# A change to a kernel

A Trainium2 kernel in raw Bass. Each change is traced through the code before it is run; then its result is given, and at the end why.

## The inputs

From the reference program:

~~~python
kernel_name = 'mk_flamingo_gated_d1_seqx_r4_d9bd2f'
~~~

The reference program's inputs, by name, type and shape:

~~~text
x: float32 [4, 1024, 256]
ctx_768: float32 [4, 154, 192]
g_xattn: float32 [1]
g_ffn: float32 [1]
L0_xattn_Wq: float32 [256, 1024]
L0_xattn_Wk: float32 [192, 1024]
L0_xattn_Wv: float32 [192, 1024]
L0_xattn_Wo: float32 [1024, 256]
L0_xattn_bo: float32 [256]
L0_ffn_up: float32 [8, 512, 256]
L0_ffn_gate: float32 [8, 512, 256]
L0_ffn_down: float32 [8, 256, 512]
L0_ffn_router: float32 [8, 256]
L0_ffn_w_up_s: float32 [512, 256]
L0_ffn_w_gate_s: float32 [512, 256]
L0_ffn_w_down_s: float32 [256, 512]
~~~

## The kernel

This version passes the check below. Parts that the changes do not touch are left out, as marked.

~~~python
from contextlib import ExitStack
import concourse.bass as bass
from concourse import mybir
P = 128
ALU = mybir.AluOpType
ACT = mybir.ActivationFunctionType
F32 = mybir.dt.float32
F32R = mybir.dt.float32r
I32 = mybir.dt.int32
BF16 = mybir.dt.bfloat16
AX_X = mybir.AxisListType.X
EPS = 1e-5
TILES = 4
BLK = TILES * P
def first(n):
    return isinstance(n, int) and n == 0
def attention(nc, x, ctxT, g_xattn, Wq, Wk, Wv, Wo, bo, x1_dram, xn2_dram):
    B, Nq, D = x.shape
# ... lines 19 to 23 left out
    NC = D // P
    KP = DC // 2
    PK = 2 * KEYS
    NB = B * Nq // BLK
# ... lines 28 to 31 left out
    with ExitStack() as ctx:
        def sb(name, shape, dt=F32):
            return ctx.enter_context(nc.sbuf_tensor(name, shape, dt))
        def sem(name):
            return ctx.enter_context(nc.semaphore(name))
# ... lines 37 to 51 left out
        xT = [sb(f"xT_{s}", [P, NC, BLK], F32R) for s in ("hi", "lo")]
# ... lines 53 to 55 left out
        tg = sb("tg", [P, 1])
# ... lines 57 to 62 left out
        ps = ctx.enter_context(nc.psum_tensor("ps", [P, 8, 512], F32))
# ... lines 64 to 73 left out
        w_in = [sem(f"w{i}_in") for i in range(5)]
        ident0 = sem("ident0"); ident_done = sem("ident_done"); zeroed = sem("zeroed")
        w_hi = sem("w_hi"); w_lo = sem("w_lo")
        gate_in = sem("gate_in"); tg_done = sem("tg_done"); tbo_done = sem("tbo_done")
        cx_in = sem("cx_in"); cx_hi = sem("cx_hi"); cx_lo = sem("cx_lo")
        kv_done = sem("kv_done"); kv_hi = sem("kv_hi"); kv_lo = sem("kv_lo")
        x_in = sem("x_in"); ln1 = sem("ln1"); xn_done = sem("xn_done"); xb_done = sem("xb_done")
        xt_done = sem("xt_done"); xt_hi = sem("xt_hi"); xt_lo = sem("xt_lo")
        q_done = sem("q_done"); q_hi = sem("q_hi"); q_lo = sem("q_lo")
        s_done = sem("s_done"); max_done = sem("max_done"); exp_done = sem("exp_done")
        rden_done = sem("rden_done"); p_done = sem("p_done")
        t_done = sem("t_done"); pt_hi = sem("pt_hi"); pt_lo = sem("pt_lo")
        pv_done = sem("pv_done"); o_hi = sem("o_hi"); o_lo = sem("o_lo")
        wo_done = sem("wo_done"); x1_done = sem("x1_done"); ln2 = sem("ln2"); xn2_done = sem("xn2_done")
        x1_out = sem("x1_out"); xn2_out = sem("xn2_out")
        chain = sem("chain"); pool_go = sem("pool_go"); dve_go = sem("dve_go")
        xb = x.rearrange("b (k t p) c -> (b k) p t c", t=TILES, p=P)
        x1b = x1_dram.rearrange("(n t p) c -> n p t c", t=TILES, p=P)
        xn2b = xn2_dram.rearrange("(n t p) c -> n p t c", t=TILES, p=P)
# ... lines 93 to 95 left out
        def _(sp):
            def load_ctx(b):
                sp.wait_ge(cx_lo, b + 1)
                sp.dma_start(cx_raw[:, :, 0:KEYS], cxb[b]).then_inc(cx_in, 16)
                sp.dma_start(cx_raw[:, :, KEYS:KEYS + MID], cxb[b, :, :, KA:KEYS]).then_inc(cx_in, 16)
                sp.dma_start(cx_raw[:, :, KEYS + MID:KEYS + P], cxb[b, :, :, 0:MID]).then_inc(cx_in, 16)
            def load_weight(i):
                w, _, p, m, stage = WEIGHTS[i]
                sp.dma_start(stage[0:p].rearrange("p (k n) -> p k n", k=m),
                             w.rearrange("(k p) n -> p k n", p=p)).then_inc(w_in[i], 16)
            sp.sem_inc(cx_lo, 1)
            load_weight(0)
            load_ctx(0)
            sp.dma_start(xw[:, 0], xb[0]).then_inc(x_in, 16)
            sp.dma_start(gate[:, :], g_xattn.rearrange("(a b) -> a b", a=1).broadcast_to([P, 1])).then_inc(gate_in, 16)
            sp.dma_start(tbo[:, :], bo.rearrange("(a b) -> a b", a=1).broadcast_to([P, D])).then_inc(gate_in, 16)
            load_weight(1)
            for i, before in ((2, 1), (3, 2), (4, 4)):
                sp.wait_ge(w_lo, before)
                load_weight(i)
            sp.wait_ge(w_lo, 5)
            def block_io(n, k, more):
                if more:
                    sp.wait_ge(x1_out, 16 * n + 1)
                    sp.dma_start(xw[:, 1 - k], xb[n + 1]).then_inc(x_in, 16)
                sp.wait_ge(x1_done, 4 * n + 8)
                sp.dma_start(x1b[n], xw[:, k]).then_inc(x1_out, 16)
                sp.wait_ge(xn2_done, n + 2)
                sp.dma_start(xn2b[n], xn).then_inc(xn2_out, 16)
            sp.sem_inc(x1_out, 1)
# ... lines 126 to 131 left out
            sp.wait_ge(x1_out, 16 * NB + 1)
            sp.wait_ge(xn2_out, 16 * NB + 1)
        @block.gpsimd
        def _(pool):
            pool.sem_inc(xn2_out, 1)
            pool.sem_inc(xn_done, 1)
            pool.sem_inc(xn2_done, 1)
            pool.memset(ident[:, :], 0.0).then_inc(ident0, 1)
            pool.wait_ge(ident0, 1)
            pool.affine_select(out=ident[:, :], in_=ident[:, :], compare_op=ALU.not_equal, fill=1.0,
                               base=0, pattern=[[-1, P]], channel_multiplier=1).then_inc(ident_done, 1)
# ... lines 143 to 145 left out
            def apply_ln1(n, k):
                pool.wait_ge(ln1, n + 1)
                pool.wait_ge(xn2_out, 16 * (n - 1) + 1 if not first(n) else 1)
                pool.sem_inc(pool_go, 1)
                for t in range(TILES):
                    pool.tensor_scalar(xn[:, t, :], xw[:, k, t, :], sc[0][:, 3, t:t + 1], sc[0][:, 4, t:t + 1],
                                       ALU.mult, ALU.add).then_inc(xn_done, 1)
            def add_bias(n, k):
                pool.wait_ge(xn_done, 4 * n + 5)
                pool.tensor_tensor(xw[:, k], xw[:, k], tbo[:, :].unsqueeze(1).broadcast_to([P, TILES, D]),
                                   ALU.add).then_inc(xb_done, 1)
            def apply_ln2(n, k, last):
# ... lines 158 to 160 left out
                pool.sem_inc(pool_go, 1)
# ... lines 162 to 165 left out
            def normalise(n, p):
                pool.wait_ge(rden_done, 8 * n + p + 1)
                pool.tensor_tensor(prob[:, p % 3].rearrange("p t (h k) -> p (t h) k", h=2),
                                   prob[:, p % 3].rearrange("p t (h k) -> p (t h) k", h=2),
                                   rden[:, p % 3].rearrange("p t h -> p (t h)").unsqueeze(2)
                                   .broadcast_to([P, 2 * TILES, KEYS]), ALU.mult).then_inc(p_done, 1)
# ... lines 172 to 178 left out
            def blk(n, k, last):
                for p in range(3, PAIRS):
                    normalise(n, p)
                    if p == 5 and not last:
                        apply_ln1(n + 1, 1 - k)
                    if p == 6 and not last:
                        add_bias(n + 1, 1 - k)
                if not last:
                    for p in range(3):
                        normalise(n + 1, p)
                apply_ln2(n, k, last)
# ... lines 190 to 195 left out
        def _(act):
            act.sem_inc(exp_done, 4)
            def weight_high(i):
                _, w, p, m, stage = WEIGHTS[i]
                act.wait_ge(w_in[i], 16)
                act.copy(w[0][:, :, :].rearrange("p k n -> p (k n)"), stage[0:p]).then_inc(w_hi, 1)
            def xt_high(n, c):
                act.wait_ge(xt_done, 2 * n + c + 1)
                act.copy(xT[0][:, c, :], ps[:, BQ, :]).then_inc(xt_hi, 1)
            def q_high(n, p):
                act.wait_ge(q_done, 8 * n + p + 1)
                act.copy(qT[0][:, p % 4, :], ps[:, BQ, :]).then_inc(q_hi, 1)
# ... lines 208 to 216 left out
            def pt_high(n, p, c):
                act.wait_ge(t_done, 3 * (8 * n + p) + c + 5)
                act.copy(pT[0][0:CH[c][1], c, :], ps[0:CH[c][1], BT + (3 * p + c) % 2, :]).then_inc(pt_hi, 1)
            def o_high(n, p):
                act.wait_ge(pv_done, 8 * n + p + 1)
                act.copy(oT[0][:, p, :], ps[:, BV, :]).then_inc(o_hi, 1)
            def cx_high(b):
                act.wait_ge(kv_done, 8 * b + 1)
                act.wait_ge(cx_in, 48 * b + 48)
                act.copy(cx[0][:, :, :], cx_raw[:, :, :]).then_inc(cx_hi, 1)
# ... lines 227 to 233 left out
            def v_high(b, j):
                r, c = V_PARTS[j]
                act.wait_ge(kv_done, 8 * b + j + 6)
                act.copy(vst[0][r, :, c], ps[r, BT + j, :].rearrange("p (a d) -> p a d", d=DH)).then_inc(kv_hi, 1)
# ... lines 238 to 270 left out
            def blk(n, b, k, last):
                for p in range(2, PAIRS):
                    step(n, b, k, p, last)
                if last:
                    o_high(n, 7)
                    return
                exps(n + 1, 0, 3)
                o_high(n, 7)
                exps(n + 1, 1, 0)
                q_high(n + 1, 2)
                exps(n + 1, 1, 1)
                q_high(n + 1, 3)
                exps(n + 1, 1, 2)
                if k == 1:
                    for j in range(4):
                        v_high(b + 1, j)
                for p in range(2):
                    step(n + 1, b + k, 1 - k, p, False)
# ... lines 289 to 291 left out
            act.activation(tg[:, :], gate[:, :], ACT.Tanh).then_inc(tg_done, 1)
# ... lines 293 to 318 left out
        def _(dve):
            def low(out, src, hi, done):
                dve.tensor_tensor(out, src, hi.bitcast(F32), ALU.subtract).then_inc(done, 1)
            dve.sem_inc(x1_done, 4)
            dve.sem_inc(o_lo, 1)
            dve.sem_inc(pt_lo, 2)
            def weight_low(i):
                _, w, p, m, stage = WEIGHTS[i]
                dve.wait_ge(w_hi, i + 1)
                low(w[1][:, :, :].rearrange("p k n -> p (k n)"), stage[0:p],
                    w[0][:, :, :].rearrange("p k n -> p (k n)"), w_lo)
# ... lines 330 to 332 left out
            def scale_link(which, base, i, done):
                v, m, s = mv[which][:, :, 1], mv[which][:, :, 0], sc[which]
                dve.wait_ge(chain, base + i + 1)
                step_, kind = divmod(i - 3, 3)
                if i == 0:
                    dve.sem_inc(dve_go, 1)
# ... lines 339 to 409 left out
            def residual(n, k, t):
# ... lines 411 to 413 left out
                dve.scalar_tensor_tensor(xw[:, k, t, :], ps[:, BT + t, 0:D], tg[:, 0:1], xw[:, k, t, :],
                                         ALU.mult, ALU.add).then_inc(x1_done, 1)
# ... lines 416 to 469 left out
            def blk(n, b, k, last):
                for p in range(2, PAIRS):
                    step(n, b, k, p, last)
                if last:
                    o_low(n, 7)
                    for t in range(TILES):
                        residual(n, k, t)
                    dve.sem_inc(chain, STAT)
                    for t in range(TILES):
                        x1_stats(n, k, t)
                    for i in range(LINKS):
                        x1_link(n, i)
                    return
                maxima(n + 1, 1, 0)
                recip(n + 1, 0)
                o_low(n, 7)
                q_low(n + 1, 2)
                residual(n, k, 0)
                maxima(n + 1, 1, 1)
                q_low(n + 1, 3)
                residual(n, k, 1)
                maxima(n + 1, 1, 2)
                residual(n, k, 2)
                maxima(n + 1, 1, 3)
                residual(n, k, 3)
                if k == 1:
                    for j in range(4):
                        v_low(b + 1, j)
                for p in range(2):
                    step(n + 1, b + k, 1 - k, p, False)
# ... lines 500 to 505 left out
            dve.sem_inc(chain, STAT)
            dve.wait_ge(tg_done, 1)
            dve.tensor_scalar(tbo[:, :], tbo[:, :], tg[:, 0:1], None, ALU.mult).then_inc(tbo_done, 1)
# ... lines 509 to 535 left out
        def _(pe):
# ... lines 537 to 557 left out
            def project_q(n, b, k, p):
# ... lines 559 to 566 left out
                mm3(ps[:, BQ, :], [(cut(wq, ALLP, c, slice(p * P, (p + 1) * P)), cut(xT, ALLP, c, ALLP))
                                   for c in range(NC)], True, True).then_inc(q_done, 1)
# ... lines 569 to 668 left out
            def blk(n, b, k, last):
                nxt = (n + 1, b + k, 1 - k)
                for p in range(2, PAIRS):
                    step(n, b, k, p, last)
                values(n, b, k, 7, 1)
                if not last:
                    scores(*nxt, 1, 0)
                values(n, b, k, 7, 2)
                if not last:
                    project_q(*nxt, 2)
                out_proj(n, 0, last)
                for t in range(1, TILES):
                    if not last:
                        scores(*nxt, 1, t)
                    if t == 1 and not last:
                        project_q(*nxt, 3)
                    out_proj(n, t, last)
                if last:
                    return
                if k == 1:
                    for j in range(4):
                        project_v(b + 1, j, n)
                for p in range(2):
                    step(*nxt, p, False)
            pe.sem_inc(kv_done, 1)
            pe.sem_inc(t_done, 4)
# ... lines 695 to 713 left out
            with pe.Fori(0, B - 1) as b:
                blk(2 * b, b, 0, False)
                blk(2 * b + 1, b, 1, False)
            blk(NB - 2, B - 1, 0, False)
            blk(NB - 1, B - 1, 1, True)
def feed_forward(nc, comb, x1_dram, g_ffn, gateT, upT, downT, routerT, gate_sT, up_sT, down_sT, out):
    T, D2 = comb.shape
    D = D2 // 2
    E, _, H = gateT.shape
    NC, HC = D // P, H // P
    NT = T // P
    NB = T // BLK
    ST = NT + E - 1
    SC = ST + 3
    EW = 3 * H * NC
    OOB = float(2 * T)
    assert HC * D == NC * H and NC == 2 and NT * E <= 256 and SC % 2 == 0
    with ExitStack() as outer:
        W = outer.enter_context(nc.sbuf_tensor("W", [P, E * EW], F32))
        Wv = W[:, :].rearrange("p (e w) -> p e w", e=E)
        ident = outer.enter_context(nc.sbuf_tensor("ident2", [P, P], F32))
        tg = outer.enter_context(nc.sbuf_tensor("tg2", [P, 1], F32))
        slot_token = outer.enter_context(nc.sbuf_tensor("slot_token", [P, SC], I32))
        tile_expert = outer.enter_context(nc.sbuf_tensor("tile_expert", [P, SC], I32))
        shared_and_route(nc, comb, x1_dram, g_ffn, gateT, upT, downT, routerT, gate_sT, up_sT, down_sT,
                         Wv, ident, tg, slot_token, tile_expert, OOB)
        routed_experts(nc, comb, W, ident, tg, slot_token, tile_expert, out, E, EW, H, T, ST)
def shared_and_route(nc, comb, x1_dram, g_ffn, gateT, upT, downT, routerT, gate_sT, up_sT, down_sT,
                     Wv, ident, tg, slot_token, tile_expert, OOB):
    T, D = comb.shape[0], comb.shape[1] // 2
    E, _, H = gateT.shape
    NC, HC, NT, NB = D // P, H // P, T // P, T // BLK
    SC = slot_token.shape[1]
    with ExitStack() as ctx:
        def sb(name, shape, dt=F32):
            return ctx.enter_context(nc.sbuf_tensor(name, shape, dt))
        def sem(name):
            return ctx.enter_context(nc.semaphore(name))
        xT = sb("xT_all", [P, NC, T])
        wg = [sb(f"wg_{s}", [P, NC, H], F32R) for s in ("hi", "lo")]
        wu = [sb(f"wu_{s}", [P, NC, H], F32R) for s in ("hi", "lo")]
        wd = [sb(f"wd_{s}", [P, HC, D], F32R) for s in ("hi", "lo")]
        xs = [sb(f"xs_{s}", [P, 2, NC, BLK], F32R) for s in ("hi", "lo")]
# ... lines 757 to 765 stand in the diff
        stage = Wv[:, E - 1, :]
        rT = sb("rT", [P, NC, E])
        rTs = [sb(f"rT_{s}", [P, NC, E], F32R) for s in ("hi", "lo")]
        gate = sb("gate2", [P, 1])
        before = sb("before", [P, P], BF16)
        ones = sb("ones", [P, P], BF16)
        count = sb("count", [P, P])
        upto = sb("upto", [P, E, E])
        token1 = sb("token1", [P, 1])
        desc = sb("desc", [P, E])
        c128 = sb("c128", [P, NT])
# ... lines 777 to 785 stand in the diff
        first = sb("first", [P, E])
        slot = sb("slot", [P, NT])
        sloti = sb("sloti", [P, 3, NT], I32)
        slotf = sb("slotf", [P, 2, NT])
# ... lines 790 to 800 stand in the diff
        h_hi = sem("h_hi"); h_lo = sem("h_lo"); y_done = sem("y_done"); base_done = sem("base_done")
        x1_in = [sem(f"x1_in{k}") for k in range(2)]; base_out = [sem(f"base_out{k}") for k in range(2)]; go = sem("go2"); routed = sem("routed")
        xn2b = comb[:, 0:D].rearrange("(n t p) c -> n p t c", t=TILES, p=P)
# ... lines 804 to 815 stand in the diff
            with sp.Fori(0, NB // 2 - 1) as i:
                for k in range(2):
                    sp.wait_ge(xt_ps, 4 * i + 2 * k + 2)
                    sp.dma_start(xl[:, k], xn2b[2 * i + k + 2]).then_inc(xl_in[k], 16)
            def base_io(i, k, more):
                sp.wait_ge(base_done, 8 * i + 4 * k + 8)
                sp.dma_start(baseb[2 * i + k], base[:, k]).then_inc(base_out[k], 16)
# ... lines 823 to 831 stand in the diff
            for k in range(2):
                base_io(NB // 2 - 1, k, False)
            for k in range(2):
# ... lines 835 to 841 stand in the diff
            pool.memset(upto[:, :, :], 1.0).then_inc(go, 1)
            pool.memset(ones[:, :], 1.0).then_inc(consts, 1)
            pool.memset(onehot[:, :, :], 0.0).then_inc(consts, 1)
            pool.iota(count[:, :], pattern=[[1, P]], base=0, channel_multiplier=0,
                      allow_small_or_imprecise_dtypes=True).then_inc(consts, 1)
            pool.iota(token1[:, :], pattern=[[0, 1]], base=1, channel_multiplier=1,
                      allow_small_or_imprecise_dtypes=True).then_inc(consts, 1)
            pool.wait_ge(go, 3)
            pool.affine_select(out=ident[:, :], in_=ident[:, :], compare_op=ALU.not_equal, fill=1.0,
                               base=0, pattern=[[-1, P]], channel_multiplier=1).then_inc(consts, 1)
            pool.affine_select(out=before[:, :], in_=before[:, :], compare_op=ALU.is_gt, fill=0.0,
# ... lines 853 to 873 stand in the diff
                                   ALU.subtract).then_inc(h_lo, 1)
            with pool.Fori(0, NB) as n:
                for j in range(HC):
                    h_low(n, j)
            pool.wait_ge(w_in, 16 * 3 * E)
        @block.scalar
# ... lines 880 to 895 stand in the diff
                act.wait_ge(gu_done, 4 * n + j + 1)
                act.activation(sg[:, j % 2, :], ps[:, 2 * (j % 2), :], ACT.Silu).then_inc(silu_done, 1)
# ... lines 898 to 907 stand in the diff
            def blk(n, k, last):
                silu(n, 2)
                high(n, 2)
                if not last:
                    x_high(n + 1, 1 - k)
                silu(n, 3)
                high(n, 3)
                if not last:
# ... lines 916 to 922 stand in the diff
            blk(NB - 1, 1, True)
        @block.vector
        def _(dve):
            links = [0]
            def link(i):
                links[0] += 1
                i.then_inc(link_s, 1)
                dve.wait_ge(link_s, links[0])
            dve.sem_inc(base_done, 4)
            dve.wait_ge(rt_in, 16)
# ... lines 933 to 953 stand in the diff
            link(dve.tensor_scalar(c128[:, :], count[:, 0:NT], float(P), None, ALU.mult))
            dve.wait_ge(logits, 1)
            lg = ps[:, LOG, 0:NT * E].rearrange("p (i e) -> p i e", e=E)
            def bc(ap, axis, shape):
                return ap.unsqueeze(axis).broadcast_to(shape)
            link(dve.tensor_reduce(top[:, :], lg, AX_X, ALU.max))
            link(dve.tensor_tensor(pick[:, :, :], lg, bc(top[:, :], 2, [P, NT, E]), ALU.is_equal))
            link(dve.tensor_tensor(pick[:, :, :], pick[:, :, :], bc(desc[:, :], 1, [P, NT, E]), ALU.mult))
# ... lines 962 to 971 stand in the diff
            link(dve.tensor_reduce(end[:, :], prod[:, :, :], AX_X, ALU.add))
            link(dve.tensor_tensor(first[:, :], end[:, :], tiles_of[:, :], ALU.subtract))
            link(dve.tensor_tensor(cmp[:, :, :], bc(count[:, 0:SC], 2, [P, SC, E]), bc(end[:, :], 1, [P, SC, E]),
# ... lines 975 to 980 stand in the diff
            link(dve.tensor_reduce(slot[:, :], pick[:, :, :], AX_X, ALU.add))
            link(dve.tensor_copy(sloti[:, 0, :], slot[:, :]))
# ... lines 983 to 1017 stand in the diff
                if not last:
                    x_low(n + 1, 1 - k)
                gated(n, 3)
                if not last:
                    gated(n + 1, 0)
# ... lines 1023 to 1029 stand in the diff
            blk(NB // 2 - 1, 1, True)
        @block.tensor
        def _(pe):
            def mm3(out, parts, first, last):
                n = 3 * len(parts)
                i = 0
                for a, b in parts:
                    for u, v in ((a[0], b[0]), (a[0], b[1]), (a[1], b[0])):
                        r = pe.matmul(out, u, v, start=first and i == 0, stop=last and i == n - 1)
                        i += 1
                return r
            def transposes(i, k):
                pe.wait_ge(xl_in[k], 16 * i + 16)
                for c in range(NC):
                    for t in range(TILES):
                        r = pe.transpose(ps[:, 2 * k + c, t * P:(t + 1) * P], xl[:, k, t, c * P:(c + 1) * P],
                                         ident[:, :])
# ... lines 1047 to 1052 stand in the diff
                             for c in range(NC)], True, True)
                return r
            def gate_up(n, k, j):
                if j == 0:
                    pe.wait_ge(xs_lo, 2 * NB + n + 1)
                for m, w in enumerate((wg, wu)):
                    r = mm3(ps[:, 2 * (j % 2) + m, :],
                            [([v[:, c, j * P:(j + 1) * P] for v in w], [v[:, k, c, :] for v in xs])
                             for c in range(NC)], True, True)
                r.then_inc(gu_done, 1)
            def down(n, j):
                pe.wait_ge(h_lo, 4 * n + j + 3)
                for t in range(TILES):
                    if j == 0:
                        pe.wait_ge(base_done, 4 * n + t + 1)
                    r = mm3(ps[:, 4 + t, 0:D], [([v[:, j, t * P:(t + 1) * P] for v in hT], [v[:, j, :] for v in wd])],
                            j == 0, j == HC - 1)
                    if j == HC - 1:
                        r.then_inc(y_done, 1)
            pe.wait_ge(consts, 7)
            pe.wait_ge(rt_lo, 1)
            transposes(0, 0)
            with pe.Fori(0, NB // 2 - 1) as i:
                transposes(i, 1)
                block_logits(i, 0)
                transposes(i + 1, 0)
                block_logits(i, 1)
# ... lines 1080 to 1086 stand in the diff
                      start=True, stop=False)
            for i in range(NT):
                r = pe.matmul(ps[:, RANK, (i + 1) * E:(NT + 1) * E].rearrange("p (i e) -> p i e", e=E), ones[:, :],
                              onehot[:, i, :].unsqueeze(1).broadcast_to([P, NT - i, E]),
# ... lines 1091 to 1103 stand in the diff
                gate_up(n, k, 3)
                down(n, 2)
                if not last:
                    pe.wait_ge(h_done, 4 * n + 3)
                    gate_up(n + 1, 1 - k, 0)
                down(n, 3)
# ... lines 1110 to 1116 stand in the diff
            blk(NB - 1, 1, True)
def routed_experts(nc, comb, W, ident, tg, slot_token, tile_expert, out, E, EW, H, T, ST):
    D = comb.shape[1] // 2
    NC, HC = D // P, H // P
    RING = LOOP = 4
    assert (ST - 3) % LOOP == 0
    with ExitStack() as ctx:
        def sb(name, shape, dt=F32):
            return ctx.enter_context(nc.sbuf_tensor(name, shape, dt))
        def sem(name):
            return ctx.enter_context(nc.semaphore(name))
        rows = [sb(f"rows{i}", [P, 2 * D]) for i in range(RING)]
        gidx = [sb(f"gidx{i}", [P, 1], I32) for i in range(2)]
        sidx = [sb(f"sidx{i}", [P, 1], I32) for i in range(2)]
        xT = sb("xT3", [P, 2, NC * P])
        sg = sb("sg3", [P, 2, H])
        h = sb("h3", [P, 2, H])
        hT = sb("hT3", [P, 2, HC * P])
        og = [sb(f"og{i}", [P, D]) for i in range(2)]
        ps = ctx.enter_context(nc.psum_tensor("ps3", [P, 8, 512], F32))
        XB, HB, YB = 4, 5, 6
        cleared = sem("cleared")
        g_idx = sem("g_idx"); s_idx = sem("s_idx"); issue = sem("issue")
        rows_in = [sem(f"rows_in{i}") for i in range(RING)]
        out_sent = [sem(f"out_sent{i}") for i in range(2)]
        xt_ps = sem("xt3_ps"); xt_sb = sem("xt3_sb"); gate_done = sem("gate3"); up_done = sem("up3"); silu_done = sem("silu3")
        h_done = sem("h3_done"); ht_ps = sem("ht3_ps"); ht_sb = sem("ht3_sb"); y_done = sem("y3")
        og_done = sem("og3")
        block = ctx.enter_context(nc.Block())
        def steps(eng, step):
            step(0, 1)
            step(0, 2)
            with eng.Fori(0, (ST - 3) // LOOP) as j:
# ... lines 1150 to 1152 left out
        def _(pool):
            last_token = pool.to_reg(T - 1)
            def gather(j, r):
# ... lines 1156 to 1159 left out
                if r >= 2:
                    pool.wait_ge(rows_in[(r - 2) % RING], 16 * (j * (LOOP // RING) + (r - 2) // RING + 1))
                    pool.sem_inc(issue, 1)
                pool.tensor_copy(gidx[r % 2][:, :], slot_token[:, bass.ds(col, 1)]).then_inc(g_idx, 1)
                pool.wait_ge(g_idx, i + 1)
                pool.sem_inc(issue, 1)
                pool.indirect_dma_start(rows[r % RING][:, :], None, comb,
                                        bass.IndirectOffsetOnAxis(gidx[r % 2][:, 0:1], 0),
                                        bounds_check=last_token, oob_is_err=False).then_inc(rows_in[r % RING], 16)
            def scatter(j, r):
                i = j * LOOP + r
                col = i if isinstance(i, int) else pool.snap(i)
                if r >= 2:
                    pool.wait_ge(out_sent[r % 2], 16 * (j * (LOOP // 2) + r // 2))
                    pool.sem_inc(issue, 1)
                pool.tensor_copy(sidx[r % 2][:, :], slot_token[:, bass.ds(col, 1)]).then_inc(s_idx, 1)
                pool.wait_ge(s_idx, i + 1)
                pool.wait_ge(og_done, i + 1)
                pool.sem_inc(issue, 1)
                pool.indirect_dma_start(out, bass.IndirectOffsetOnAxis(sidx[r % 2][:, 0:1], 0), og[r % 2][:, :],
# ... lines 1180 to 1194 left out
        def _(act):
            def rows_out(j, r):
                act.wait_ge(xt_ps, j * LOOP + r + 1)
                act.copy(xT[:, r % 2, :], ps[:, XB, 0:NC * P]).then_inc(xt_sb, 1)
            def silu(j, r):
                i = j * LOOP + r
                act.wait_ge(gate_done, i + 1)
                if r >= 2:
                    act.wait_ge(h_done, i - 1)
                act.activation(sg[:, r % 2, :], ps[:, 2 * (r % 2), :], ACT.Silu).then_inc(silu_done, 1)
# ... lines 1205 to 1211 left out
        def _(dve):
            def step(j, r):
                i = j * LOOP + r - 1
                r = r - 1
                dve.wait_ge(silu_done, i + 1)
                dve.wait_ge(up_done, i + 1)
                dve.tensor_tensor(h[:, r % 2, :], ps[:, 2 * (r % 2) + 1, :], sg[:, r % 2, :], ALU.mult)\
                   .then_inc(h_done, 1)
# ... lines 1220 to 1223 left out
                dve.wait_ge(y_done, i + 1)
                dve.scalar_tensor_tensor(og[r % 2][:, :], ps[:, YB + r % 2, 0:D], tg[:, 0:1],
                                         rows[r % RING][:, D:2 * D], ALU.mult, ALU.add).then_inc(og_done, 1)
# ... lines 1227 to 1229 left out
        def _(pe):
            def transposes(j, r):
# ... lines 1232 to 1235 left out
                for c in range(NC):
                    k = pe.transpose(ps[:, XB, c * P:(c + 1) * P], rows[r % RING][:, c * P:(c + 1) * P], ident[:, :])
                k.then_inc(xt_ps, 1)
            def expert_at(i):
                e = pe.value_load(tile_expert[0:1, bass.ds(i, 1)], min_val=0, max_val=E - 1)
                return pe.snap(e * EW)
            def product(j, r, m, at, done):
                for c in range(NC):
                    k = pe.matmul(ps[:, 2 * (r % 2) + m, :], xT[:, r % 2, c * P:(c + 1) * P],
                                  W[:, bass.ds(at + (2 * c + m) * H, H)], start=c == 0, stop=c == NC - 1)
                k.then_inc(done, 1)
            def h_transposes(j, r):
                i = j * LOOP + r
                pe.wait_ge(h_done, i + 1)
# ... lines 1250 to 1254 left out
            def down(j, r):
# ... lines 1256 to 1263 left out
                k.then_inc(y_done, 1)
            def step(j, r):
# ... lines 1266 to 1268 left out
                if r >= 2:
                    pe.wait_ge(h_done, i - 1)
# ... lines 1271 to 1282 left out
def program(nc, ins, out, tokens, dim):
    comb = nc.dram_tensor("comb_dram", (tokens, 2 * dim), F32).ap()
# ... lines 1285 to 1314 left out
~~~

## The check

Each version is built for the chip and then run in the instruction-level simulator with its race detector on. The run must end, and the outputs must be finite and agree with the reference within bounds. A version can fail by a data race, a semaphore race, a deadlock, NaN or inf, wrong values, a read of memory that it has not written, or a refusal by the build. The simulator fills memory that was never written with NaN and refuses most reads of bytes that still belong to an earlier tile.

## Change 1, to the kernel above

~~~diff
--- before.py
+++ after.py
@@ -757,9 +757,11 @@
         hT = [sb(f"hT_{s}", [P, HC, BLK], F32R) for s in ("hi", "lo")]
         work = sb("work", [P, 4096])
         xl = work[:, 0:2048].rearrange("p (a t c) -> p a t c", a=2, t=TILES)
-        row1 = work[:, 0:2048].bitcast(BF16).rearrange("p (i r) -> p i r", i=NT)
-        col1 = work[:, 2048:2048 + NT * SC // 2].bitcast(BF16).rearrange("p (i a) -> p i a", i=NT)
-        colv = work[:, 2048 + NT * SC // 2:2048 + 3 * NT * SC // 2].bitcast(BF16).rearrange("p (i w) -> p i w", i=NT)
+        hot = Wv[:, E - 2:E, :].rearrange("p e w -> p (e w)")
+        HOT = [0, NT * P // 2, (NT * P + NT * SC) // 2, (NT * P + 3 * NT * SC) // 2]
+        row1 = hot[:, HOT[0]:HOT[1]].bitcast(BF16).rearrange("p (i r) -> p i r", i=NT)
+        col1 = hot[:, HOT[1]:HOT[2]].bitcast(BF16).rearrange("p (i a) -> p i a", i=NT)
+        colv = hot[:, HOT[2]:HOT[3]].bitcast(BF16).rearrange("p (i w) -> p i w", i=NT)
         base = work[:, 0:2048].rearrange("p (a t c) -> p a t c", a=2, t=TILES)
         sg = work[:, 2048:3072].rearrange("p (a c) -> p a c", a=2)
         hf = work[:, 3072:4096].rearrange("p (a c) -> p a c", a=2)
@@ -777,9 +779,9 @@
         top = sb("top", [P, NT])
         pick = sb("pick", [P, NT, E])
         onehot = sb("onehot", [P, NT + 1, E], BF16)
-        many = sb("many", [P, E])
-        cmp = work[:, 0:SC * E].rearrange("p (a e) -> p a e", e=E)
-        cmpn = work[:, 512:512 + E * NT].rearrange("p (e i) -> p e i", e=E)
+        cmp = hot[:, HOT[3]:HOT[3] + SC * E].rearrange("p (a e) -> p a e", e=E)
+        cmpn = hot[:, HOT[3] + SC * E:HOT[3] + (SC + NT) * E].rearrange("p (e i) -> p e i", e=E)
+        ranks = sb("ranks", [P, (NT + 1) * E])
         tiles_of = sb("tiles_of", [P, E])
         prod = sb("prod", [P, E, E])
         end = sb("end", [P, E])
@@ -790,11 +792,12 @@
         tab = sb("tab", [P, 4, SC])
         et = sb("et", [P, SC])
         ps = ctx.enter_context(nc.psum_tensor("ps2", [P, 8, 512], F32))
-        LOG, RANK, TAB = 6, 7, 5
+        LOG, RANK, TAB = 6, 7, 0
         sh_in = sem("sh_in"); rt_in = sem("rt_in"); rt_lo = sem("rt_lo"); g_in = sem("g_in"); consts = sem("consts")
         sh_hi = sem("sh_hi"); sh_lo = sem("sh_lo"); w_in = sem("w_in")
-        xl_in = [sem(f"xl_in{k}") for k in range(2)]; xt_ps = sem("xt_ps"); x_sum = sem("x_sum")
+        xl_in = [sem(f"xl_in{k}") for k in range(2)]; xt_ps = sem("xt_ps"); x_kept = sem("x_kept")
         logits = sem("logits"); onehot_done = sem("onehot_done"); rank_done = sem("rank_done")
+        rank_read = sem("rank_read"); table_read = sem("table_read")
         place_done = sem("place_done"); table_done = sem("table_done"); tg_done = sem("tg2_done")
         link_s = sem("link2"); xs_hi = sem("xs_hi"); xs_lo = sem("xs_lo")
         gu_done = sem("gu_done"); silu_done = sem("silu_done"); h_done = sem("h_done")
@@ -804,12 +807,18 @@
         baseb = comb[:, D:2 * D].rearrange("(n t p) c -> n p t c", t=TILES, p=P)
         x1b = x1_dram.rearrange("(n t p) c -> n p t c", t=TILES, p=P)
         block = ctx.enter_context(nc.Block())
+        def load_expert(eng, e):
+            for j, w in enumerate((gateT, upT)):
+                eng.dma_start(Wv[:, e, 0:2 * NC * H].rearrange("p (k j h) -> p k j h", k=NC, j=2)[:, :, j, :],
+                              w[e].rearrange("(k p) h -> p k h", p=P)).then_inc(w_in, 16)
+            eng.dma_start(Wv[:, e, 2 * NC * H:3 * NC * H].rearrange("p (k c) -> p k c", k=HC),
+                          downT[e].rearrange("(k p) c -> p k c", p=P)).then_inc(w_in, 16)
         @block.sync
         def _(sp):
+            sp.dma_start(xl[:, 0], xn2b[0]).then_inc(xl_in[0], 16)
             sp.dma_start(rT[:, :, :], routerT.rearrange("(k p) e -> p k e", p=P)).then_inc(rt_in, 16)
+            sp.dma_start(xl[:, 1], xn2b[1]).then_inc(xl_in[1], 16)
             sp.dma_start(gate[:, :], g_ffn.rearrange("(a b) -> a b", a=1).broadcast_to([P, 1])).then_inc(g_in, 16)
-            sp.dma_start(xl[:, 0], xn2b[0]).then_inc(xl_in[0], 16)
-            sp.dma_start(xl[:, 1], xn2b[1]).then_inc(xl_in[1], 16)
             for j, w in enumerate((gate_sT, up_sT, down_sT)):
                 sp.dma_start(stage[:, j * 1024:(j + 1) * 1024].rearrange("p (k n) -> p k n", n=w.shape[1]),
                              w.rearrange("(k p) n -> p k n", p=P)).then_inc(sh_in, 16)
@@ -823,9 +832,12 @@
                 if more:
                     sp.wait_ge(base_out[k], 16 * i + 16)
                     sp.dma_start(base[:, k], x1b[2 * i + k + 2]).then_inc(x1_in[k], 16)
-            sp.wait_ge(table_done, 1)
+            sp.wait_ge(xt_ps, 2 * NB)
             for k in range(2):
                 sp.dma_start(base[:, k], x1b[k]).then_inc(x1_in[k], 16)
+            sp.wait_ge(table_done, 1)
+            for e in (E - 2, E - 1):
+                load_expert(sp, e)
             with sp.Fori(0, NB // 2 - 1) as i:
                 base_io(i, 0, True)
                 base_io(i, 1, True)
@@ -835,7 +847,6 @@
                 sp.wait_ge(base_out[k], 16 * (NB // 2))
         @block.gpsimd
         def _(pool):
-            pool.sem_inc(x_sum, 2)
             pool.sem_inc(h_lo, 2)
             pool.memset(ident[:, :], 0.0).then_inc(go, 1)
             pool.memset(before[:, :], 1.0).then_inc(go, 1)
@@ -853,21 +864,8 @@
                                base=0, pattern=[[1, P]], channel_multiplier=-1).then_inc(consts, 1)
             pool.affine_select(out=upto[:, :, :], in_=upto[:, :, :], compare_op=ALU.is_ge, fill=0.0,
                                base=0, pattern=[[1, E], [-1, E]], channel_multiplier=0).then_inc(consts, 1)
-            def load_expert(e):
-                for j, w in enumerate((gateT, upT)):
-                    pool.dma_start(Wv[:, e, 0:2 * NC * H].rearrange("p (k j h) -> p k j h", k=NC, j=2)[:, :, j, :],
-                                   w[e].rearrange("(k p) h -> p k h", p=P)).then_inc(w_in, 16)
-                pool.dma_start(Wv[:, e, 2 * NC * H:3 * NC * H].rearrange("p (k c) -> p k c", k=HC),
-                               downT[e].rearrange("(k p) c -> p k c", p=P)).then_inc(w_in, 16)
-            for e in range(E - 1):
-                load_expert(e)
-            with pool.Fori(0, NB // 2) as i:
-                for k in range(2):
-                    pool.wait_ge(xs_lo, 4 * i + 2 * k + 2)
-                    pool.tensor_tensor(xT[:, :, bass.ds(i * (2 * BLK) + k * BLK, BLK)], xs[0][:, k].bitcast(F32),
-                                       xs[1][:, k].bitcast(F32), ALU.add).then_inc(x_sum, 1)
-            pool.wait_ge(sh_lo, 3)
-            load_expert(E - 1)
+            for e in range(E - 2):
+                load_expert(pool, e)
             def h_low(n, j):
                 pool.wait_ge(h_hi, 4 * n + j + 1)
                 pool.tensor_tensor(hT[1][:, j, :], hf[:, j % 2, :], hT[0][:, j, :].bitcast(F32),
@@ -880,16 +878,22 @@
         def _(act):
             act.wait_ge(g_in, 16)
             act.activation(tg[:, :], gate[:, :], ACT.Tanh).then_inc(tg_done, 1)
-            with act.Fori(0, NB // 2) as i:
-                for k in range(2):
-                    act.wait_ge(x_sum, 2 * i + k + 1)
-                    for c in range(NC):
-                        act.wait_ge(xt_ps, 4 * i + 2 * k + c + 1)
-                        act.copy(xs[0][:, k, c, :], ps[:, 2 * k + c, :]).then_inc(xs_hi, 1)
-            for j, w in enumerate((wg, wu, wd)):
+            def rows_high(i, k):
+                for c in range(NC):
+                    act.wait_ge(xt_ps, 4 * i + 2 * k + c + 1)
+                    act.copy(xs[0][:, k, c, :], ps[:, 2 * k + c, :]).then_inc(xs_hi, 1)
+                act.copy(xT[:, 0, bass.ds(i * (2 * BLK) + k * BLK, BLK)], ps[:, 2 * k, :]).then_inc(x_kept, 1)
+            def weight_high(j):
+                w = (wg, wu, wd)[j]
                 act.wait_ge(sh_in, 48)
                 act.copy(w[0][:, :, :].rearrange("p k n -> p (k n)"), stage[:, j * 1024:(j + 1) * 1024])\
                    .then_inc(sh_hi, 1)
+            with act.Fori(0, NB // 2 - 1) as i:
+                for k in range(2):
+                    rows_high(i, k)
+            for k in range(2):
+                rows_high(NB // 2 - 1, k)
+                weight_high(k)
             def x_high(n, k):
                 act.copy(xs[0][:, k], xT[:, :, bass.ds(n * BLK, BLK)]).then_inc(xs_hi, 1)
             def silu(n, j):
@@ -898,10 +902,10 @@
             def high(n, j):
                 act.wait_ge(h_done, 4 * n + j + 1)
                 act.copy(hT[0][:, j, :], hf[:, j % 2, :]).then_inc(h_hi, 1)
-            act.wait_ge(x_sum, NB + 2)
+            act.wait_ge(x_kept, 2 * NB)
             act.wait_ge(logits, 1)
             x_high(0, 0)
-            act.wait_ge(table_done, 1)
+            weight_high(2)
             for j in range(2):
                 silu(0, j)
                 high(0, j)
@@ -916,7 +920,9 @@
                     for j in range(2):
                         silu(n + 1, j)
                         high(n + 1, j)
-            with act.Fori(0, NB // 2 - 1) as i:
+            blk(0, 0, False)
+            blk(1, 1, False)
+            with act.Fori(1, NB // 2 - 1) as i:
                 blk(2 * i, 0, False)
                 blk(2 * i + 1, 1, False)
             blk(NB - 2, 0, False)
@@ -933,21 +939,40 @@
             link(dve.tensor_copy(rTs[0][:, :, :], rT[:, :, :]))
             dve.tensor_tensor(rTs[1][:, :, :], rT[:, :, :], rTs[0][:, :, :].bitcast(F32), ALU.subtract)\
                .then_inc(rt_lo, 1)
-            with dve.Fori(0, NB // 2) as i:
-                for k in range(2):
-                    for c in range(NC):
-                        dve.wait_ge(xs_hi, 4 * i + 2 * k + c + 1)
-                        dve.tensor_tensor(xs[1][:, k, c, :], ps[:, 2 * k + c, :], xs[0][:, k, c, :].bitcast(F32),
-                                          ALU.subtract).then_inc(xs_lo, 1)
-            for j, w in enumerate((wg, wu, wd)):
+            def rows_low(i, k):
+                for c in range(NC):
+                    dve.wait_ge(xs_hi, 4 * i + 2 * k + c + 1)
+                    dve.tensor_tensor(xs[1][:, k, c, :], ps[:, 2 * k + c, :], xs[0][:, k, c, :].bitcast(F32),
+                                      ALU.subtract).then_inc(xs_lo, 1)
+                dve.tensor_copy(xT[:, 1, bass.ds(i * (2 * BLK) + k * BLK, BLK)], ps[:, 2 * k + 1, :])\
+                   .then_inc(x_kept, 1)
+            def weight_low(j):
+                w = (wg, wu, wd)[j]
                 dve.wait_ge(sh_hi, j + 1)
                 dve.tensor_tensor(w[1][:, :, :].rearrange("p k n -> p (k n)"), stage[:, j * 1024:(j + 1) * 1024],
                                   w[0][:, :, :].rearrange("p k n -> p (k n)").bitcast(F32),
                                   ALU.subtract).then_inc(sh_lo, 1)
+            with dve.Fori(0, NB // 2 - 1) as i:
+                for k in range(2):
+                    rows_low(i, k)
+            for k in range(2):
+                rows_low(NB // 2 - 1, k)
+                weight_low(k)
             def x_low(n, k):
                 dve.wait_ge(xs_hi, n + 2 * NB + 1)
                 dve.tensor_tensor(xs[1][:, k], xT[:, :, bass.ds(n * BLK, BLK)], xs[0][:, k].bitcast(F32),
                                   ALU.subtract).then_inc(xs_lo, 1)
+            def gated(n, j):
+                dve.wait_ge(h_lo, 4 * n + j + 1)
+                dve.wait_ge(silu_done, 4 * n + j + 1)
+                dve.tensor_tensor(hf[:, j % 2, :], ps[:, 2 * (j % 2) + 1, :], sg[:, j % 2, :],
+                                  ALU.mult).then_inc(h_done, 1)
+            def add_base(n, i, k):
+                dve.wait_ge(x1_in[k], 16 * i + 16)
+                for t in range(TILES):
+                    dve.wait_ge(y_done, 4 * n + t + 1)
+                    dve.scalar_tensor_tensor(base[:, k, t, :], ps[:, 4 + t, 0:D], tg[:, 0:1], base[:, k, t, :],
+                                             ALU.mult, ALU.add).then_inc(base_done, 1)
             x_low(0, 0)
             dve.wait_ge(consts, 7)
             link(dve.tensor_scalar(desc[:, :], count[:, 0:E], -1.0, float(E), ALU.mult, ALU.add))
@@ -962,10 +987,16 @@
             link(dve.tensor_reduce(top[:, :], pick[:, :, :], AX_X, ALU.max))
             dve.tensor_tensor(onehot[:, 0:NT, :], pick[:, :, :], bc(top[:, :], 2, [P, NT, E]), ALU.is_equal)\
                .then_inc(onehot_done, 1)
+            weight_low(2)
+            dve.wait_ge(tg_done, 1)
+            gated(0, 0)
             dve.wait_ge(rank_done, 1)
-            rank = ps[:, RANK, 0:NT * E].rearrange("p (i e) -> p i e", e=E)
-            link(dve.tensor_copy(many[:, :], ps[:, RANK, NT * E:NT * E + E]))
-            link(dve.tensor_tensor(cmpn[:, :, :], bc(c128[:, :], 1, [P, E, NT]), bc(many[:, :], 2, [P, E, NT]),
+            dve.tensor_copy(ranks[:, :], ps[:, RANK, 0:(NT + 1) * E]).then_inc(rank_read, 1)
+            gated(0, 1)
+            dve.wait_ge(rank_read, 1)
+            rank = ranks[:, 0:NT * E].rearrange("p (i e) -> p i e", e=E)
+            many = ranks[:, NT * E:(NT + 1) * E]
+            link(dve.tensor_tensor(cmpn[:, :, :], bc(c128[:, :], 1, [P, E, NT]), bc(many, 2, [P, E, NT]),
                                    ALU.is_lt))
             link(dve.tensor_reduce(tiles_of[:, :], cmpn[:, :, :], AX_X, ALU.add))
             link(dve.tensor_tensor(prod[:, :, :], upto[:, :, :], bc(tiles_of[:, :], 1, [P, E, E]), ALU.mult))
@@ -975,6 +1006,8 @@
                                    ALU.is_ge))
             link(dve.tensor_reduce(et[:, :], cmp[:, :, :], AX_X, ALU.add))
             dve.tensor_scalar(tile_expert[:, :], et[:, :], float(E - 1), None, ALU.min).then_inc(routed, 1)
+            gated(0, 2)
+            x_low(1, 1)
             link(dve.scalar_tensor_tensor(pick[:, :, :], bc(first[:, :], 1, [P, NT, E]), float(P), rank,
                                           ALU.mult, ALU.add))
             link(dve.tensor_tensor(pick[:, :, :], pick[:, :, :], onehot[:, 0:NT, :], ALU.mult))
@@ -983,35 +1016,26 @@
             link(dve.tensor_scalar(sloti[:, 1, :], sloti[:, 0, :], P - 1, None, ALU.bitwise_and))
             link(dve.tensor_scalar(sloti[:, 2, :], sloti[:, 0, :], 7, None, ALU.logical_shift_right))
             link(dve.tensor_copy(slotf[:, :, :], sloti[:, 1:3, :]))
+            gated(0, 3)
             dve.tensor_tensor(row1, bc(count[:, :], 1, [P, NT, P]), bc(slotf[:, 0, :], 2, [P, NT, P]),
                               ALU.is_equal).then_inc(place_done, 1)
+            gated(1, 0)
             link(dve.tensor_tensor(col1, bc(count[:, 0:SC], 1, [P, NT, SC]), bc(slotf[:, 1, :], 2, [P, NT, SC]),
                                    ALU.is_equal))
             dve.tensor_scalar(colv[:, :, 0:SC], col1, token1[:, 0:1], None, ALU.mult).then_inc(place_done, 1)
             dve.tensor_tensor(colv[:, :, SC:2 * SC], col1, bc(count[:, 0:NT], 2, [P, NT, SC]), ALU.mult)\
                .then_inc(place_done, 1)
+            add_base(0, 0, 0)
+            gated(1, 1)
             dve.wait_ge(table_done, 1)
             link(dve.tensor_copy(tab[:, 0, :], ps[:, TAB, 0:SC]))
-            link(dve.scalar_tensor_tensor(tab[:, 1, :], ps[:, TAB, SC:2 * SC], float(P), tab[:, 0, :],
-                                          ALU.mult, ALU.add))
+            dve.scalar_tensor_tensor(tab[:, 1, :], ps[:, TAB, SC:2 * SC], float(P), tab[:, 0, :],
+                                     ALU.mult, ALU.add).then_inc(table_read, 1)
+            dve.wait_ge(table_read, 1)
             link(dve.tensor_scalar(tab[:, 2, :], tab[:, 0, :], 0.0, OOB, ALU.is_equal, ALU.mult))
             dve.scalar_tensor_tensor(slot_token[:, :], tab[:, 1, :], -1.0, tab[:, 2, :], ALU.add, ALU.add)\
                .then_inc(routed, 1)
             dve.wait_ge(routed, 2)
-            def gated(n, j):
-                dve.wait_ge(h_lo, 4 * n + j + 1)
-                dve.wait_ge(silu_done, 4 * n + j + 1)
-                dve.tensor_tensor(hf[:, j % 2, :], ps[:, 2 * (j % 2) + 1, :], sg[:, j % 2, :],
-                                  ALU.mult).then_inc(h_done, 1)
-            def add_base(n, i, k):
-                dve.wait_ge(x1_in[k], 16 * i + 16)
-                for t in range(TILES):
-                    dve.wait_ge(y_done, 4 * n + t + 1)
-                    dve.scalar_tensor_tensor(base[:, k, t, :], ps[:, 4 + t, 0:D], tg[:, 0:1], base[:, k, t, :],
-                                             ALU.mult, ALU.add).then_inc(base_done, 1)
-            dve.wait_ge(tg_done, 1)
-            for j in range(2):
-                gated(0, j)
             def blk(i, k, last):
                 n = 2 * i + k
                 gated(n, 2)
@@ -1023,7 +1047,8 @@
                 add_base(n, i, k)
                 if not last:
                     gated(n + 1, 1)
-            with dve.Fori(0, NB // 2 - 1) as i:
+            blk(0, 1, False)
+            with dve.Fori(1, NB // 2 - 1) as i:
                 blk(i, 0, False)
                 blk(i, 1, False)
             blk(NB // 2 - 1, 0, False)
@@ -1047,6 +1072,7 @@
                     r.then_inc(xt_ps, 1)
             def block_logits(i, k):
                 pe.wait_ge(xs_lo, 4 * i + 2 * k + 2)
+                pe.wait_ge(x_kept, 4 * i + 2 * k + 2)
                 for t in range(TILES):
                     r = mm3(ps[:, LOG, bass.ds(i * (2 * TILES * E) + (k * TILES + t) * E, E)],
                             [([w[:, k, c, t * P:(t + 1) * P] for w in xs], [w[:, c, :] for w in rTs])
@@ -1080,7 +1106,7 @@
             transposes(NB // 2 - 1, 1)
             block_logits(NB // 2 - 1, 0)
             block_logits(NB // 2 - 1, 1).then_inc(logits, 1)
-            pe.wait_ge(sh_lo, 3)
+            pe.wait_ge(sh_lo, 2)
             gate_up(0, 0, 0)
             pe.wait_ge(onehot_done, 1)
             pe.matmul(ps[:, RANK, 0:(NT + 1) * E], before[:, :], onehot[:, :, :].rearrange("p i e -> p (i e)"),
@@ -1091,13 +1117,20 @@
                               start=False, stop=i == NT - 1)
             r.then_inc(rank_done, 1)
             gate_up(0, 0, 1)
-            pe.wait_ge(place_done, 3)
-            for i in range(NT):
-                r = pe.matmul(ps[:, TAB, 0:2 * SC], row1[:, i, :], colv[:, i, :], start=i == 0, stop=i == NT - 1)
-            r.then_inc(table_done, 1)
-            def blk(n, k, last):
+            pe.wait_ge(sh_lo, 3)
+            pe.wait_ge(rank_read, 1)
+            def slot_table():
+                pe.wait_ge(place_done, 3)
+                for i in range(NT):
+                    r = pe.matmul(ps[:, TAB, 0:2 * SC], row1[:, i, :], colv[:, i, :], start=i == 0,
+                                  stop=i == NT - 1)
+                r.then_inc(table_done, 1)
+                pe.wait_ge(table_read, 1)
+            def blk(n, k, last, table=False):
                 down(n, 0)
                 pe.wait_ge(h_done, 4 * n + 1)
+                if table:
+                    slot_table()
                 gate_up(n, k, 2)
                 down(n, 1)
                 pe.wait_ge(h_done, 4 * n + 2)
@@ -1110,7 +1143,9 @@
                 if not last:
                     pe.wait_ge(h_done, 4 * n + 4)
                     gate_up(n + 1, 1 - k, 1)
-            with pe.Fori(0, NB // 2 - 1) as i:
+            blk(0, 0, False)
+            blk(1, 1, False, table=True)
+            with pe.Fori(1, NB // 2 - 1) as i:
                 blk(2 * i, 0, False)
                 blk(2 * i + 1, 1, False)
             blk(NB - 2, 0, False)
~~~

### Trace

**Step 1, the hunks in order.**
- Views: `row1`, `col1`, `colv` leave `work` for `hot`, the last two experts of `Wv`, and `stage` is the last expert.
- `cmp` and `cmpn` go to `hot`. `many` becomes part of the new `ranks`.
- `TAB` goes from bank 5 to bank 0. `x_sum` goes; `x_kept`, `rank_read`, `table_read` arrive.
- SP: loads are reordered, `base` loads wait on `xt_ps`, and experts E-2 and E-1 load after `table_done`.
- Pool: the `xT` sum is removed, and it loads E-2 experts.
- ACT: `rows_high` also copies half 0 of `xT` and increments `x_kept`. Weights are split in three, and block pair 0 is peeled.
- DVE: `rows_low` copies half 1 of `xT` and also increments `x_kept`. Routing is interleaved with block 0 and part of block 1.
- PE: `block_logits` waits on `x_kept`, and the table matmuls move into block 1.

**Step 2, shapes and the `hot` layout.** `stage` slices of 1024 fit `NC * H`, so H = 512 and EW = 3072. The old `row1` view of 4096 bf16 against `[P, NT, P]` gives NT = 32, hence NB = 8. `NT * E <= 256` allows E up to 8. With E = 8, SC = 42: `row1` is 0..2048, `col1` ..2720, `colv` ..4064, `cmp` ..4400, `cmpn` ..4656, out of 6144. Stage slices begin at 3072, 4096 and 5120. The first two are overlapped, the third is not. `weight_low(0)` and `weight_low(1)` stand before all routing writes on DVE, and each waits for ACT through `sh_hi`. `weight_low(2)` reads from 5120 up, which no hot view reaches.

**Step 3, do the late expert loads overwrite live bytes?** SP waits `table_done`. PE issues the table matmuls after `sh_lo` 3 and `place_done` 3, so stage 2 has been read, and the one-hot operands have been read by the matmuls that signal. `cmp` and `cmpn` are consumed by linked DVE reductions earlier. Pool writes only experts 0..E-3. `w_in` is waited at its whole total, `16 * 3 * E`, so its two issuers cannot substitute for each other.

**Step 4, `work`.** Can `base` land on an `xl` still being read? There are 2 increments per block over 8 blocks, so `sp.wait_ge(xt_ps, 2 * NB)` is 16, the last transpose. `sg` and `hf` no longer share bytes with `col1` or `colv`, which makes dropping ACT's `table_done` wait harmless.

**Step 5, deadlock around the table.** DVE runs gated(0,0), the ranks copy, gated(0,1), gated(0,2), `x_low(1,1)`, gated(0,3), `row1`, gated(1,0), `col1`/`colv`, `add_base(0,0,0)`, gated(1,1), and only then `table_done`.
PE in block 1 needs `base_done` 5..8 for `down(1, 0)`. The initial 4 plus `add_base(0,0,0)` gives 8. That add needs `y_done` 1..4 from `down(0, 3)`, issued in block 0. gated(1,1) needs `silu_done` 6 from `gate_up(1, 1, 1)`, issued at the end of block 0, and `h_lo` 6, which is 2 plus four lows of block 0. `gate_up(1,1,0)` needs `xs_lo` 18, given by `x_low(1,1)` after `xs_hi` 18. `rank_read` follows gated(0,0), whose `gate_up` precedes the rank matmuls. Nothing here is circular.

**Step 6, bank 0 for the table.** Before `slot_table`, PE waits `h_done` 5. gated(1,0) follows `silu_done` 5, so ACT has left bank 0 and DVE has left bank 1. `pe.wait_ge(table_read, 1)` keeps `gate_up(1, 1, 2)` off bank 0. Bank 7 is read once by the `ranks` copy, and nothing writes it again.

**Step 7, trip counts.** PE and ACT run blocks 0 and 1, then `Fori(1, 3)` gives 2..5, then 6 and 7. DVE has block 0 by hand, `blk(0, 1)`, i = 1 and 2, then i = 3. The hand order for block 0 matches `blk`.

**Step 8, does `x_kept` identify both readers?** Two engines increment it:
`act.copy(xT[:, 0, ...], ps[:, 2 * k, :]).then_inc(x_kept, 1)` and `dve.tensor_copy(xT[:, 1, ...], ps[:, 2 * k + 1, :]).then_inc(x_kept, 1)`.
PE waits `pe.wait_ge(x_kept, 4 * i + 2 * k + 2)`, an intermediate value.

Trip i = 0: PE issues `transposes(0, 0)` and `transposes(0, 1)` before `block_logits(0, 0)`. So `xt_ps` can reach 4 without any `x_kept`. ACT's waits in `rows_high` are only on `xt_ps`; the former `act.wait_ge(x_sum, ...)` is gone. ACT may therefore finish (0,0) and (0,1), giving `x_kept` = 2, with no DVE increment. PE's wait for 2 is then met by ACT alone.

Does the adjacent `pe.wait_ge(xs_lo, 2)` close it? `xs_lo` 2 is incremented by the second subtract in `rows_low`. The `xT` copy of bank 1 comes after that subtract on DVE, so `xs_lo` does not cover it. After `block_logits(0, 0)`, PE runs `transposes(1, 0)`, which writes banks 0 and 1. Its only wait is on `xl_in[0]`, whose DMA waited on `xt_ps`, not on the DVE copy. Bank 1 can thus be overwritten while DVE still reads it.

Middle trip, i = 1, k = 0: the wait is 6. `block_logits(0, 1)` wanted 4. Increments of 4 from ACT and 2 from DVE also make 6, after ACT has finished (1,1), whose transposes are already issued. The ambiguity recurs each trip.

**Step 9, is this only a timing curiosity?** By the cost table in the Trainium skill's "VectorE: DVE Perf Modes", a 512-column PSUM read costs ACT about 0.57 µs and DVE about 0.66 µs. DVE's first keep probably precedes ACT's second, so the expected data are probably right in a run. The order is still not established by any wait, since increments from two unsynchronised engines are interchangeable.

**Step 10, the final `x_kept` and the `xT` halves.** ACT's `act.wait_ge(x_kept, 2 * NB)` is 16, the whole total, so x_high reads both halves complete. `x_low(0, 0)` waits for that ACT copy through `xs_hi`. PE's last wait, 4*3 + 2 + 2 = 16, is sound too. Only the intermediate ones are defective.

**Step 11, operands and space.** `ranks` is [P, 264] fp32, 1056 bytes more, less the removed `many`. Free space is not totalled here. The `xT` copies are PSUM to SBUF on ACT and DVE, both legal, and `ranks` is written before either view is read.

**Step 12, weighing.** The peeled schedule, the table bank and the aliased stage hold. The shared semaphore does not: PE's wait at 4i + 2k + 2 can be met by ACT running one half-trip ahead in place of DVE. Its consequence is a race on bank 1, and the ambiguous wait is present structurally from the first trip. The forecast is a semaphore race on `x_kept`, with a data race on PSUM bank 1 the next likeliest report.

Verdict before the run: it fails with a semaphore race (chance of passing: 8 in 100).

### Result

The version failed with a data race.

~~~text
PsumBankConflict: PSUM bank conflict (core 0): Activation READ(ps2) and the earlier DVE READ(ps2) both use PSUM bank 0, partitions 0-31, and nothing orders them: the earlier instruction is DVE instruction #1069 and engine Activation is only synchronized with DVE instructions through #1068.
Prior Instruction I-6459 : DVE TensorTensor wait:S[xs_hi]>=R[DVE_tmp_6456] out=[dt.float32r@xs_lo_set:[[2048, 128], [1, 512]]] in=[dt.float32@ps2_set:[[4096, 128], [1, 512]], dt.float32@xs_hi_set:[[2048, 128], [1, 512]]] op=AluOpType.subtract  update:S[xs_lo]++1
Current Instruction I-6251 : ACT TensorCopy out=[dt.float32@xT_all_set:R[Activation_tmp_6256][[8192, 128], [1, 512]]] in=[dt.float32@ps2_set:[[4096, 128], [1, 512]]]  update:S[x_kept]++1
~~~

## Trying a fix

The message names two reads of PSUM bank 0: DVE's subtract I-6459, which waits on `xs_hi`, and ACT's `xT` copy I-6251, which increments `x_kept`. In `rows_high`, the first `xs_hi` increment releases `rows_low` to read bank `2 * k`; two instructions later ACT reads that bank again for `xT[:, 0]`, with no wait. Two engines may not read one bank quadrant at once. The added ACT copy set this off. Each kept copy must precede the increment that passes its bank on. Copying half 0 before `xs_hi`, and half 1 before the second `xs_lo`, supplies that without a new wait. PE's `xs_lo` wait then covers both, so step 8's ambiguous intermediate `x_kept` wait can go; the total of 16 stays.

~~~diff
--- before.py
+++ after.py
@@ -880,8 +880,9 @@
             act.activation(tg[:, :], gate[:, :], ACT.Tanh).then_inc(tg_done, 1)
             def rows_high(i, k):
+                act.wait_ge(xt_ps, 4 * i + 2 * k + 1)
+                act.copy(xT[:, 0, bass.ds(i * (2 * BLK) + k * BLK, BLK)], ps[:, 2 * k, :]).then_inc(x_kept, 1)
                 for c in range(NC):
                     act.wait_ge(xt_ps, 4 * i + 2 * k + c + 1)
                     act.copy(xs[0][:, k, c, :], ps[:, 2 * k + c, :]).then_inc(xs_hi, 1)
-                act.copy(xT[:, 0, bass.ds(i * (2 * BLK) + k * BLK, BLK)], ps[:, 2 * k, :]).then_inc(x_kept, 1)
             def weight_high(j):
                 w = (wg, wu, wd)[j]
@@ -943,8 +944,9 @@
                 for c in range(NC):
                     dve.wait_ge(xs_hi, 4 * i + 2 * k + c + 1)
+                    if c == 1:
+                        dve.tensor_copy(xT[:, 1, bass.ds(i * (2 * BLK) + k * BLK, BLK)], ps[:, 2 * k + 1, :])\
+                           .then_inc(x_kept, 1)
                     dve.tensor_tensor(xs[1][:, k, c, :], ps[:, 2 * k + c, :], xs[0][:, k, c, :].bitcast(F32),
                                       ALU.subtract).then_inc(xs_lo, 1)
-                dve.tensor_copy(xT[:, 1, bass.ds(i * (2 * BLK) + k * BLK, BLK)], ps[:, 2 * k + 1, :])\
-                   .then_inc(x_kept, 1)
             def weight_low(j):
                 w = (wg, wu, wd)[j]
@@ -1073,5 +1075,4 @@
             def block_logits(i, k):
                 pe.wait_ge(xs_lo, 4 * i + 2 * k + 2)
-                pe.wait_ge(x_kept, 4 * i + 2 * k + 2)
                 for t in range(TILES):
                     r = mm3(ps[:, LOG, bass.ds(i * (2 * TILES * E) + (k * TILES + t) * E, E)],
~~~

ACT leaves bank `2 * k` before DVE is released to it, and DVE's kept copy precedes the increment that PE awaits, so both banks are free before the next transposes. All counts stay: `x_kept` still totals 16, and it is waited on only there. The removed PE wait rests on in-order completion within ACT and DVE. A later fault in the interleaved routing or in the table's bank could still show, though the printed waits there appear to hold. Chance of passing: 82 in 100.

The patched version stopped with an error in the simulator.

~~~text
RuntimeError: Attempt to update semaphore #156 w_in but it's being used by a software dma
~~~

### A second try, on top of the first

The bank 0 report is gone, and another fault that it hid now shows: the simulator refuses an update of semaphore #156, `w_in`, because a software DMA is using it. The change hands `load_expert` an engine but keeps one semaphore. Pool issues 3 loads for each of E-2 experts, software DMAs, on `w_in`; after `table_done` SP issues 6 more, hardware DMAs, with `.then_inc(w_in, 16)`. Step 3 checked only the total. The SP loads need a semaphore of their own, `w_late`, of which 16 * 6 is awaited; `w_in` then ends at 16 * 3 * (E - 2). Moving those loads to Pool would instead put a wait for `table_done` before its lows. No other printed semaphore is shared between Pool DMAs and SP DMAs.

~~~diff
--- before.py
+++ after.py
@@ -795,5 +795,5 @@
         LOG, RANK, TAB = 6, 7, 0
         sh_in = sem("sh_in"); rt_in = sem("rt_in"); rt_lo = sem("rt_lo"); g_in = sem("g_in"); consts = sem("consts")
-        sh_hi = sem("sh_hi"); sh_lo = sem("sh_lo"); w_in = sem("w_in")
+        sh_hi = sem("sh_hi"); sh_lo = sem("sh_lo"); w_in = sem("w_in"); w_late = sem("w_late")
         xl_in = [sem(f"xl_in{k}") for k in range(2)]; xt_ps = sem("xt_ps"); x_kept = sem("x_kept")
         logits = sem("logits"); onehot_done = sem("onehot_done"); rank_done = sem("rank_done")
@@ -808,10 +808,10 @@
         x1b = x1_dram.rearrange("(n t p) c -> n p t c", t=TILES, p=P)
         block = ctx.enter_context(nc.Block())
-        def load_expert(eng, e):
+        def load_expert(eng, e, done):
             for j, w in enumerate((gateT, upT)):
                 eng.dma_start(Wv[:, e, 0:2 * NC * H].rearrange("p (k j h) -> p k j h", k=NC, j=2)[:, :, j, :],
-                              w[e].rearrange("(k p) h -> p k h", p=P)).then_inc(w_in, 16)
+                              w[e].rearrange("(k p) h -> p k h", p=P)).then_inc(done, 16)
             eng.dma_start(Wv[:, e, 2 * NC * H:3 * NC * H].rearrange("p (k c) -> p k c", k=HC),
-                          downT[e].rearrange("(k p) c -> p k c", p=P)).then_inc(w_in, 16)
+                          downT[e].rearrange("(k p) c -> p k c", p=P)).then_inc(done, 16)
         @block.sync
         def _(sp):
@@ -838,5 +838,5 @@
             sp.wait_ge(table_done, 1)
             for e in (E - 2, E - 1):
-                load_expert(sp, e)
+                load_expert(sp, e, w_late)
             with sp.Fori(0, NB // 2 - 1) as i:
                 base_io(i, 0, True)
@@ -866,5 +866,5 @@
                                base=0, pattern=[[1, E], [-1, E]], channel_multiplier=0).then_inc(consts, 1)
             for e in range(E - 2):
-                load_expert(pool, e)
+                load_expert(pool, e, w_in)
             def h_low(n, j):
                 pool.wait_ge(h_hi, 4 * n + j + 1)
@@ -874,5 +874,6 @@
                 for j in range(HC):
                     h_low(n, j)
-            pool.wait_ge(w_in, 16 * 3 * E)
+            pool.wait_ge(w_in, 16 * 3 * (E - 2))
+            pool.wait_ge(w_late, 16 * 3 * 2)
         @block.scalar
         def _(act):
~~~

Each semaphore now has one kind of DMA behind it, and Pool awaits both full totals, so every expert has landed before Pool's program ends. One more semaphore is taken; its number should stay below 256, with `w_in` at 156. SP still issues its loads after `table_done`, so the hot views are dead by then. The remaining risk is a fault later in the run, in the peeled blocks or in the routed experts, which the trace's counts do not suggest. Chance of passing: 85 in 100.

The patched version passed the check.

The run confirms that both reports are gone with both patches in (not run on a chip); it tested no hunk alone. Each kept copy now stands before the increment that passes its bank on, which cures the fault. Three claims are too strong. In the first try, the kept copy need not "precede the increment": a wait for DVE's subtract would also have ordered ACT's read. Nor is that patch "without a new wait": it adds a wait line on `xt_ps` in `rows_high`, at the count of the loop's own first wait. In the second try, moving the late loads to Pool need not put the wait "before its lows"; Pool could wait and load after its `h_low` loop.

## Why change 1 failed

The deciding rule is the Trainium skill's PSUM page: two engines on one bank and quadrant at once raise `PSUM_COLLISION`, reads against reads included, and colliding reads mostly get wrong data. On hardware the results would be at risk whenever the two reads overlap (not run). In the passing kernel before the change, ACT's row loop read each filled bank once, before its `xs_hi`, and `xT` was summed by Pool from SBUF.

The second rule is the simulator's refusal: a semaphore in use by a software DMA may not be updated by SP's hardware DMA. The Trainium skill's DMA page likewise advises one dedicated semaphore. Before the change, Pool alone issued every expert load, so `w_in` had one kind of DMA behind it. In the changed version Pool still waited only for the whole total, which the sharing could not meet early; what the sharing would do on a chip was not run.

The trace in hindsight. No step compared ACT's added read of bank `2 * k` with DVE's subtract on that bank. Step 8 quoted `act.copy(xT[:, 0, ...], ps[:, 2 * k, :])` but asked only what its `x_kept` increment meant to PE. Step 11 closed both keep copies with "both legal", which settles access, not sharing. Step 9's "the expected data are probably right" weighed only bank 1 and left out the two reads of bank `2 * k`. Step 12's ranking was therefore wrong.

Step 3 saw the two issuers of `w_in` and checked only whether the total could mislead a wait, not whether Pool's and SP's DMAs may share a semaphore.

Step 6 says of bank 7 that "nothing writes it again". In fact `down` writes `ps[:, 4 + t, 0:D]`, bank 7 at t = 3; PE's `rank_read` wait makes that safe.

Step 8's fault stands in the printed code: ACT alone can bring `x_kept` to 2, and 4 + 2 gives 6. No run reported it. The patched version lacks it: PE no longer waits on `x_kept`, because DVE's keep now precedes the second `xs_lo`, and ACT's keep precedes the `xs_hi` behind it.

To carry over. When a change adds another PSUM access on one engine, list every other engine's access to that bank and quadrant, reads included, and find the wait that orders each pair. A read placed after the increment that releases the other engine is not covered by that increment. When DMAs move to another issuing engine, check their semaphore too: the simulator refuses a hardware DMA's update of a semaphore that a software DMA is using.
